# A change to a kernel

A Trainium2 kernel in raw Bass. Each change is traced through the code before it is run; then its result is given, and at the end why.

## The inputs

The reference program's inputs, by name, type and shape:

~~~text
x: float32 [6250, 256]
src: int32 [106250]
dst: int32 [106250]
L0_gnn_W_gcn: float32 [256, 64]
L0_gnn_b_gcn: float32 [64]
L0_gnn_W_out: float32 [64, 256]
L0_gnn_b_out: float32 [256]
L0_mix_w_qkv: float32 [256, 768]
L0_mix_b_qkv: float32 [768]
L0_mix_kln_g: float32 [32]
L0_mix_kln_b: float32 [32]
L0_mix_vln_g: float32 [32]
L0_mix_vln_b: float32 [32]
L0_mix_w1: float32 [256, 256]
L0_mix_b1: float32 [256]
L0_mix_w2: float32 [256, 256]
L0_mix_b2: float32 [256]
L0_ffn_Wr: float32 [256, 8]
L0_ffn_br: float32 [8]
L0_ffn_W1: float32 [8, 256, 256]
L0_ffn_b1: float32 [8, 256]
L0_ffn_g1: float32 [8, 256]
L0_ffn_be1: float32 [8, 256]
L0_ffn_m1: float32 [8, 256]
L0_ffn_v1: float32 [8, 256]
L0_ffn_W2: float32 [8, 256, 256]
L0_ffn_b2: float32 [8, 256]
L0_ffn_g2: float32 [8, 256]
L0_ffn_be2: float32 [8, 256]
L0_ffn_m2: float32 [8, 256]
L0_ffn_v2: float32 [8, 256]
L0_ffn_Wo: float32 [8, 256, 256]
L0_ffn_bo: float32 [8, 256]
L1_gnn_W: float32 [256, 256]
L1_gnn_att_src: float32 [8, 32]
L1_gnn_att_dst: float32 [8, 32]
L1_gnn_bias: float32 [256]
L1_mix_w_qkv: float32 [256, 1536]
L1_mix_w_out: float32 [512, 256]
L1_mix_b_out: float32 [256]
L1_ffn_W_gat: float32 [256, 16]
L1_ffn_att_src: float32 [4, 4]
L1_ffn_att_dst: float32 [4, 4]
L1_ffn_b_gat: float32 [16]
L1_ffn_ln_gamma: float32 [16]
L1_ffn_ln_beta: float32 [16]
L1_ffn_W1: float32 [4, 256, 512]
L1_ffn_b1: float32 [4, 512]
L1_ffn_W2: float32 [4, 512, 256]
L1_ffn_b2: float32 [4, 256]
L1_ffn_edge_index: int32 [2, 131072]
~~~

## The kernel

This version passes the check below. Parts that the changes do not touch are left out, as marked.

~~~python
import math
from contextlib import ExitStack
import concourse.bass as bass
from concourse import mybir
F32 = mybir.dt.float32
BF16 = mybir.dt.bfloat16
I32 = mybir.dt.int32
U32 = mybir.dt.uint32
ALU = mybir.AluOpType
ACT = mybir.ActivationFunctionType
AXX = mybir.AxisListType.X
ENG = mybir.EngineType
P = 128
N = 6250
D = 256
C = D // P
W = -(-N // P)
NP = W * P
TPI = 7
ITER = W // TPI
# ... lines 21 to 27 left out
PARTS = 3
GCOL = GCN + 1
GPAD = PARTS * GCOL + 1
GH, GC = 8, 32
GROW = GH * GC + GH
E0, E1 = 8, 4
# ... lines 34 to 52 left out
class Phase:
    def __init__(self, nc, tag, side="left"):
        self.nc, self.tag, self.ctx, self.sems, self.side = nc, tag, ExitStack(), [], side
# ... lines 56 to 62 left out
    def sb(self, name, shape, dt=F32):
        return self.ctx.enter_context(self.nc.sbuf_tensor(f"{self.tag}_{name}", shape, dt, side=self.side))
    def ps(self, name, shape, dt=F32):
        return self.ctx.enter_context(self.nc.psum_tensor(f"{self.tag}_{name}", shape, dt))
    def sem(self, name):
        self.sems.append(self.nc.alloc_semaphore(f"{self.tag}_{name}"))
        return self.sems[-1]
class Steps:
    def __init__(self, eng, sem, start=0):
        self.eng, self.sem, self.n = eng, sem, start
    def then(self, ins):
        ins.then_inc(self.sem, 1)
        self.n += 1
        self.eng.wait_ge(self.sem, self.n)
def rows(ap):
    return ap.rearrange("(c p) n -> p c n", p=P)
def spread(ap, n=P):
    return ap.partition_broadcast(n)
def constants(nc, R):
    with Phase(nc, "cst") as f:
        made = f.sem("made")
        row_i = f.sb("row_i", [P, P], I32)
        with nc.Block() as block:
            @block.gpsimd
            def _(g):
# ... lines 88 to 98 left out
def degrees(nc, R, A):
    BAT = 16
    TURNS = GB // (2 * BAT)
    with Phase(nc, "deg") as f:
# ... lines 103 to 121 left out
        with nc.Block() as block:
            @block.sync
            def _(s):
# ... lines 125 to 132 left out
            def _(v):
# ... lines 134 to 166 left out
            def _(a):
                a.wait_ge(cut, 1)
                for w in range(W):
                    if w:
                        a.wait_ge(signed, w)
                    a.activation(junk[:, :], dstw[:, :], ACT.Sign, bias=edge[:, w:w + 1],
# ... lines 173 to 176 left out
            def _(t):
# ... lines 178 to 180 left out
                with t.Fori(0, TURNS) as i:
# ... lines 182 to 189 left out
def ranked_tables(nc, R, tag, start, rec, nblocks, nslots, src_ix, dst_rel, wtab, perm, drow=None, places=None, packed=False):
    J = -(-nslots // P)
    with Phase(nc, tag) as f:
# ... lines 193 to 197 left out
        rank = f.sb("rank", [P, 1])
# ... lines 199 to 229 left out
        with nc.Block() as block:
            @block.gpsimd
            def _(g):
# ... lines 233 to 235 left out
                for j in range(J):
                    g.indirect_dma_start(edge[:, j] if packed else edge[:, j].rearrange("p e k -> p (e k)"), None, rec,
                                         bass.IndirectOffsetOnAxis(blk_i[:, j:j + 1], 0)).then_inc(gath[j], 16)
            @block.vector
            def _(v):
# ... lines 241 to 256 left out
                st.then(v.tensor_scalar(less[0:W, :], key[0:W, :], col[0:W, 3, 0:1], None, ALU.is_lt, ALU.add,
                                        accum_out=rank[0:W, 0:1]))
                st.then(v.tensor_scalar(move[0:W, :], R.iota[0:W, 0:W], rank[0:W, 0:1], None, ALU.is_equal))
# ... lines 260 to 306 left out
            def _(t):
# ... lines 308 to 314 left out
                if places is not None:
                    mm = t.matmul(po[0:1, 3 * W:4 * W], rank[0:W, 0:1], R.ident[0:W, 0:W], start=True, stop=True)
# ... lines 317 to 323 left out
            @block.sync
            def _(s):
                s.wait_ge(tabbed, 1)
                with nc.allow_non_contiguous_dma(reason="one number per slot, once"):
                    s.dma_start(R.wdram[0:J * P].rearrange("(j p) -> p j", p=P), win_i[:, :]).then_inc(wout, 16)
                s.wait_ge(wout, 16)
                s.dma_start(wtab[0:1, :], R.wdram[0:J * P].unsqueeze(0)).then_inc(wout, 16)
                if drow is not None:
                    s.wait_ge(short, 1)
                    s.dma_start(drow.rearrange("(j p) e -> p j e", p=P), dstb[:, :, :]).then_inc(rout, 16)
# ... lines 334 to 348 stand in the diff
        self.s_seen = f.sem("seen")
        self.s_xn, self.s_tp, self.s_xt, self.s_xr = (f.sem(n) for n in ("xn", "tp", "xt", "xr"))
    def statistics(self, v, i):
        for j in range(TPI):
            self.tile_statistics(v, i, j)
        self.aggregate(v, i)
    def tile_statistics(self, v, i, j):
        v.bn_stats(self.stats[:, j], xtile(self.R, TPI * i + j)).then_inc(self.s_stat, 1)
    def aggregate(self, v, i):
        v.wait_ge(self.s_stat, TPI * i + TPI)
# ... lines 359 to 363 left out
    def normalise(self, v, i):
        R = self.R
# ... lines 366 to 369 left out
        for j in range(TPI):
            v.tensor_scalar(self.xn[:, j], xtile(R, TPI * i + j), self.mv[:, j, 0:1], self.rstd[:, j:j + 1],
                            ALU.subtract, ALU.mult).then_inc(self.s_xn, 1)
    @staticmethod
    def turns(engine, turn):
        with engine.Fori(0, ITER - 1) as i:
# ... lines 376 to 380 left out
    def place(self, i, j):
        return j if self.sets == 1 else TPI * (i % self.sets) + j
    def scalar_copy(self, a, i, j, keep=None):
        a.wait_ge(self.s_tp, TPI * i + j + 1)
        src = self.pt[:, j % 2, 0:C * P].rearrange("p (c t) -> p c t", c=C)
        if keep is None:
            a.activation(self.xt[:, self.place(i, j)], src, ACT.Copy).then_inc(self.s_xt, 1)
            a.sem_inc(self.s_xr, 1)
            return
        a.activation(self.xt[:, self.place(i, j)], src, ACT.Copy).then_inc(self.s_xt, 1)
        place = self.R.XT[:, :, :].rearrange("p c (w t) -> p c w t", t=P)[:, :, bass.ds(keep, 1), :]
        a.activation(place.rearrange("p c a t -> p c (a t)"), src, ACT.Copy).then_inc(self.s_xr, 1)
    def tensor(self, t, i, j):
        t.wait_ge(self.s_xn, TPI * i + j + 1)
        t.wait_ge(self.s_xr, TPI * i + (j - 1 if j >= 2 else 0))
        for c in range(C):
            mm = t.transpose(self.pt[:, j % 2, c * P:(c + 1) * P], self.xn[:, j, c * P:(c + 1) * P], self.R.ident[:, :])
        mm.then_inc(self.s_tp, 1)
def table0(nc, R, A):
    with Phase(nc, "tab0") as f:
        SETS = 2
        nm = Norm(f, R, SETS)
# ... lines 403 to 405 left out
        bsum = f.sb("bsum", [PARTS, 2 * HEADS])
        bias = f.sb("bias", [PARTS, Prelude.KV])
        bpart = f.sb("bpart", [PARTS, PARTS, Prelude.KV], BF16)
        bsel = f.sb("bsel", [PARTS, Prelude.KV], BF16)
# ... lines 410 to 414 left out
        s_xd = [f.sem(f"xd{j}") for j in range(SETS * TPI)]
        wkv = Prelude.weights(R)
        G, hd = 2 * HEADS, HC0
        with nc.Block() as block:
            @block.sync
            def _(s):
                s.dma_start(wext[:, :, :], rows(A.gcn_w)).then_inc(s_w, 16)
                s.dma_start(wkv, rows(A.m0_kv)).then_inc(s_kv, 16)
                s.dma_start(bias[:, :], spread(A.m0_bkv, PARTS)).then_inc(s_kv, 16)
                for i in range(ITER):
                    for j in range(TPI):
                        n = TPI * i + j
                        s.wait_ge(nm.s_xt, n + 1)
                        s.dma_start(R.xtd[n:n + 1, :, :].rearrange("a p d -> p (a d)"),
                                    nm.xt[:, nm.place(i, j)].rearrange("p c t -> p (c t)"))\
                            .then_inc(s_xd[nm.place(i, j)], 16)
# ... lines 431 to 435 left out
                for k in range(SETS):
                    for j in range(TPI):
                        s.wait_ge(s_xd[nm.place(k, j)], 16 * ((ITER + SETS - 1 - k) // SETS))
            @block.gpsimd
            def _(g):
                for n in range(W):
                    g.wait_ge(nm.s_xn, n + 1)
                    g.tensor_tensor(R.X[:, n, :], R.X[:, n, :], nm.xn[:, n % TPI], ALU.add).then_inc(s_xa, 1)
            @block.vector
            def _(v):
# ... lines 446 to 449 left out
                def cut(i):
                    part = [tabt[:, i % 2, :, k * GCOL:k * GCOL + GCN] for k in range(PARTS)]
# ... lines 452 to 467 left out
                for i in range(ITER):
# ... lines 469 to 473 left out
                    if i == 1:
                        v.wait_ge(s_kv, 32)
                        b3 = bias[:, :].rearrange("p (g e) -> p g e", g=G)
                        st.then(v.tensor_reduce(bsum[:, :], b3, AXX, ALU.add))
                        st.then(v.tensor_scalar(bsum[:, :], bsum[:, :], 1.0 / hd, None, ALU.mult))
                        st.then(v.tensor_tensor(b3, b3, bsum[:, :].unsqueeze(2).to_broadcast([PARTS, G, hd]), ALU.subtract))
                        for k in range(PARTS):
                            st.then(v.tensor_copy(bpart[:, k], bias[:, :]))
                            if k + 1 < PARTS:
                                st.then(v.tensor_tensor(bias[:, :], bias[:, :], bpart[:, k], ALU.subtract))
                        st.then(v.tensor_scalar(R.brow[:, :], bpart[:, 0], R.ident[0:PARTS, 0:1], None, ALU.mult))
                        for k in range(1, PARTS):
                            st.then(v.tensor_scalar(bsel[:, :], bpart[:, k], R.ident[0:PARTS, k:k + 1], None, ALU.mult))
# ... lines 487 to 495 left out
            def _(a):
# ... lines 497 to 503 left out
                def normalise(i, j):
# ... lines 505 to 511 left out
                    a.activation(nm.xn[:, j], R.X[:, n, :], ACT.Identity, bias=less[:, j:j + 1],
# ... lines 513 to 516 left out
                for i in range(ITER):
                    for j in range(TPI):
                        if i >= SETS:
                            a.wait_ge(s_ep, TPI * (i - SETS) + j + 1)
                            a.wait_ge(s_xd[nm.place(i, j)], 16 * (i // SETS))
# ... lines 522 to 532 left out
            def _(t):
                t.wait_ge(s_w, 16)
                nm.tensor(t, 0, 0)
                for i in range(ITER):
                    for j in range(TPI):
                        n = TPI * i + j
                        if n + 1 < W:
                            t.wait_ge(nm.s_xt, n + 1 if j + 1 == TPI else n)
                            nm.tensor(t, *divmod(n + 1, TPI))
                        t.wait_ge(nm.s_xt, n + 1)
# ... lines 543 to 548 left out
class Prelude:
# ... lines 550 to 553 left out
    KV = 2 * HEADS * HC0
# ... lines 555 to 564 left out
    def __init__(self, f, nc, R, A):
        self.nc, self.R, self.A = nc, R, A
        self.GROUPS = Stage1.first()
        self.wkv = self.weights(R)
        at = C * self.KV
        self.kc = self.store(R, at, self.KCB * self.KROW).rearrange("p (k n) -> p k n", k=self.KCB)
        at += self.KCB * self.KROW
        self.xtb = self.store(R, at, self.XTB * C * P).rearrange("p (k c t) -> p k c t", k=self.XTB, c=C)
        at += self.XTB * C * P
        self.sq = self.store(R, at, 2 * self.KV).rearrange("p (k n) -> p k n", k=2)
        at += 2 * self.KV
        self.mid = self.store(R, at, 4 * self.HALFKV).rearrange("p (k n) -> p k n", k=4)
        assert at + 4 * self.HALFKV <= C * NP
        self.rows = f.sb("rows", [P, self.ROWS, GROUP, GPAD], BF16)
        self.hot = f.sb("hot", [P, self.HOTS, P, GROUP], BF16)
        self.count = f.sb("count", [P, P, GROUP], BF16)
        self.zero = f.sb("zero", [P, 512], BF16)
        self.ones = f.sb("oneb", [PARTS, P], BF16)[:, :]
        self.gcol = f.sb("gcol", [P, 2])
        self.vrow = f.sb("vrow", [P, 2, self.HALFKV])
        self.ssum = f.sb("ssum", [P, 2, 2 * HEADS])
        self.std = f.sb("std", [P, 2, 2 * HEADS])
        self.rs = f.sb("rs", [P, 2 * HEADS])
        self.pe = f.ps("pe", [P, 2, 512])
        self.pkv = f.ps("pkv", [P, 2, 512])
        self.pacc = f.ps("pacc", [P, 512])
        self.psv = f.ps("psv", [P, 512])
        self.s_st, self.s_made, self.s_hot, self.s_sum, self.s_acc, self.s_zero, self.s_one = (
            f.sem(n) for n in ("st", "made", "hot", "sum", "acc", "zero", "one"))
        self.s_rows = [f.sem(f"rows{b}") for b in range(self.ROWS)]
        self.s_xt = [f.sem(f"xt{k}") for k in range(self.XTB)]
        self.s_c, self.s_kvp, self.s_kc, self.s_sq, self.s_red, self.s_var, self.s_std, self.s_k1, self.s_kv = (
            f.sem(n) for n in ("c", "kvp", "kc", "sq", "red", "var", "std", "k1", "kv"))
    def windows(self, engine, q):
        _, ws = self.nc.values_load_multi_w_load_instructions(
            self.R.gwin[0:1, GROUP * q:GROUP * (q + 1)], engines=(engine,), min_val=0, max_val=W - 1,
            skip_runtime_bounds_check_because="a number of a window")
# ... lines 602 to 611 left out
    def sync(self, s):
        A = self.A
        for n in range(W):
            if n >= self.XTB:
                s.wait_ge(self.s_kvp, n - self.XTB + 1)
            s.dma_start(self.xtb[:, n % self.XTB].rearrange("p c t -> p (c t)"),
                        self.R.xtd[n:n + 1, :, :].rearrange("a p d -> p (a d)")).then_inc(self.s_xt[n % self.XTB], 16)
            if n == self.XTB - 1:
                s.dma_start(self.gcol[:, :], A.m0_kcol).then_inc(self.s_c, 16)
                for k in range(2):
                    s.dma_start(self.vrow[:, k, :], spread(A.m0_vrow[k])).then_inc(self.s_c, 16)
    def pool(self, g):
        for q in range(self.GROUPS):
# ... lines 625 to 627 left out
            for u in range(GROUP):
                t = GROUP * q + u
                g.indirect_dma_start(self.rows[:, b, u, :], None, self.R.tab0,
                                     bass.IndirectOffsetOnAxis(self.R.gsrc[:, t:t + 1], 0)).then_inc(self.s_rows[b], 16)
    def tensor(self, t):
        R = self.R
        def edges(q):
            b = q % self.ROWS
            t.wait_ge(self.s_hot, q + 1)
            t.wait_ge(self.s_rows[b], 16 * GROUP * (q // self.ROWS + 1))
            if q >= 2:
                t.wait_ge(self.s_acc, GROUP * (q - 1))
            for u in range(GROUP):
                for k in range(PARTS):
                    mm = t.matmul(self.pe[:, q % 2, u * GCOL:(u + 1) * GCOL], self.hot[:, q % self.HOTS, :, u],
                                  self.rows[:, b, u, k * GCOL:(k + 1) * GCOL], start=(k == 0), stop=(k == PARTS - 1))
            mm.then_inc(self.s_sum, 1)
        def keys(n):
            t.wait_ge(self.s_xt[n % self.XTB], 16 * (n // self.XTB + 1))
            if n >= 2:
                t.wait_ge(self.s_sq, n - 1)
                t.wait_ge(self.s_kc, 2 * (n - 1))
            for c in range(C):
                t.matmul(self.pkv[:, n % 2, :], self.xtb[:, n % self.XTB, c], self.wkv[:, c, :], start=(c == 0), stop=False)
            t.matmul(self.pkv[:, n % 2, :], self.ones, R.brow[:, :], start=False, stop=True).then_inc(self.s_kvp, 1)
        def outer(n):
            t.wait_ge(self.s_k1, n + 1)
            kc = self.kc[:, n % self.KCB]
            for b in range(self.PAIRS):
                t.matmul(self.pacc[:, b * self.VCOL:(b + 1) * self.VCOL], kc[:, b * P:(b + 1) * P],
                         kc[:, self.HALFKV + b * self.VCOL:self.HALFKV + (b + 1) * self.VCOL], start=False, stop=False,
                         skip_group_check=True)
            t.matmul(self.psv[:, 0:self.PAIRS * self.VCOL], R.ones[:, :], kc[:, self.HALFKV:self.KROW], start=(n == 0),
                     stop=(n == W - 1)).then_inc(self.s_kv, 1)
        t.wait_ge(self.s_zero, 1)
        t.matmul(self.pacc[:, :], self.zero[:, 0:P], self.zero[:, :], start=True, stop=False, skip_group_check=True)
        for n in range(W + 2):
            if n < W:
                keys(n)
            if n >= 2:
                outer(n - 2)
            for q in self.share(n) if n < W else ():
                edges(q)
# ... lines 671 to 693 left out
        R = self.R
        st = Steps(v, self.s_st)
# ... lines 696 to 774 left out
    st.then(g.affine_select(out=v, in_=v, compare_op=ALU.is_ge, fill=0.0, base=0,
                            pattern=[[-width, n], [0, width]], channel_multiplier=1))
    st.then(g.affine_select(out=v, in_=v, compare_op=ALU.is_ge, fill=0.0, base=width - 1,
                            pattern=[[width, n], [0, width]], channel_multiplier=-1))
def fold0(nc, R, A):
    with Phase(nc, "fold0") as f:
# ... lines 781 to 793 left out
        with nc.Block() as block:
            @block.sync
            def _(s):
# ... lines 797 to 801 left out
            def _(g):
                block_mask(g, Steps(g, made), diag, HC0)
            @block.vector
            def _(v):
# ... lines 806 to 822 left out
            def _(t):
# ... lines 824 to 842 left out
class RouterSort:
# ... lines 844 to 852 left out
    def __init__(self, f, nc, R, A):
        self.nc, self.R, self.A = nc, R, A
        assert 1 << self.LOG == FE and 1 << self.FREE == FB and (W - 1) % self.COUNTS == 0
        self.key = [f.sb(f"skey{k}", [P, FB]) for k in range(2)]
        self.part = f.sb("spart", [P, 1], I32)
        self.gray = f.sb("sgray", [P, 2], I32)
        self.bits = f.sb("sbits", [P, 8], I32)
        self.sign = f.sb("ssign", [P, 9])
        self.cnt = f.sb("scnt", [P, W])
        self.s_rec, self.s_part, self.s_step, self.s_piece, self.s_back, self.s_cnt, self.s_out = (
            f.sem(n) for n in ("srec", "spart", "sstep", "spiece", "sback", "scnt", "sout"))
# ... lines 864 to 945 left out
    def quarter(self, u, part, lo, hi):
        at, of = (max(part - 2, 0), 2) if self.turns(u) else (part, 4)
# ... lines 948 to 975 left out
class Stage1:
# ... lines 977 to 992 left out
        mark, at = cls.need(0), 0
# ... lines 994 to 1035 left out
    def __init__(self, f, nc, R, A):
        self.nc, self.R, self.A = nc, R, A
# ... lines 1038 to 1068 left out
        self.xn = f.sb("xn", [P, TPI, D])
        self.xt = f.sb("xt", [P, C, TOK])
# ... lines 1071 to 1088 left out
        self.s_bs, self.s_mv, self.s_var, self.s_std, self.s_xn = (f.sem(n) for n in ("bs", "mv", "var", "std", "xn"))
# ... lines 1090 to 1093 left out
        self.at = {u: k for k, u in enumerate(self.uses())}
# ... lines 1095 to 1107 left out
    def windows(self, engine, n):
        _, ws = self.nc.values_load_multi_w_load_instructions(
            self.R.gperm[0:1, TPI * n:TPI * (n + 1)], engines=(engine,), min_val=0, max_val=W - 1,
            skip_runtime_bounds_check_because="a number of a window")
# ... lines 1112 to 1121 left out
    def sync(self, s):
        A, R = self.A, self.R
# ... lines 1124 to 1136 left out
        s.dma_start(self.bg[:, :], spread(A.gcn_b)).then_inc(self.s_c, 16)
        s.dma_start(self.wr[:, :, :], rows(A.f0_wr)).then_inc(self.s_c, 16)
        s.dma_start(self.br[:, :], spread(A.f0_br)).then_inc(self.s_c, 16)
# ... lines 1140 to 1148 left out
    def pool(self, g):
        self.sort.pool(g)
        for q in range(self.GROUPS):
# ... lines 1152 to 1154 left out
            for u in range(GROUP):
                t = GROUP * (self.first() + q) + u
                g.indirect_dma_start(self.rows[:, b, u, :], None, self.R.tab0,
                                     bass.IndirectOffsetOnAxis(self.R.gsrc[:, t:t + 1], 0)).then_inc(self.s_rows[b], 16)
    def tensor(self, t):
        R = self.R
# ... lines 1161 to 1212 left out
        def logits(n):
            take("lg", n, 0)
            t.wait_ge(self.s_sa, self.free[self.at["xt", n, self.PAIRS - 1]][1])
# ... lines 1216 to 1238 left out
        def layer(c, e, l, k):
# ... lines 1240 to 1248 left out
            if e == 0 and l == 0 and k == 0:
                t.wait_ge(self.s_sa, self.free[self.at["xt", c, self.PAIRS - 1]][1])
# ... lines 1251 to 1332 left out
    def scalar(self, a):
        def arrived(what, n, k):
            a.wait_ge(self.s_side, self.at[what, n, k] + 1)
        def mixed(n, q):
            arrived("mix", n, q)
            fb, h = divmod(q, 2)
            a.activation(self.hid[:, fb, h * HALF:(h + 1) * HALF], self.side[:, 0:HALF], ACT.Gelu,
                         bias=self.R.beff[:, fb:fb + 1]).then_inc(self.s_sa, 1)
# ... lines 1341 to 1371 left out
        def hidden(c, e, l, k):
# ... lines 1373 to 1379 left out
            a.activation((self.h1, self.h2)[l][:, fb, h * HALF:(h + 1) * HALF], self.ph[:, m % 3, 0:HALF], ACT.Relu,
                         bias=self.shift[:, l, i:i + 1], scale=self.scale[:, l, i:i + 1]).then_inc(self.s_g, 1)
# ... lines 1382 to 1426 left out
    def vector(self, v):
        R = self.R
        st = Steps(v, self.s_st)
# ... lines 1430 to 1444 left out
        def add_edges(qs):
            for q in qs:
                one_hot(q + self.HOTS - 1)
                t = GROUP * (self.first() + q)
                _, ws = self.nc.values_load_multi_w_load_instructions(
                    R.gwin[0:1, t:t + GROUP], engines=(ENG.DVE,), min_val=0, max_val=W - 1,
                    skip_runtime_bounds_check_because="a count of at most W - 1 windows")
# ... lines 1452 to 1493 left out
        def deviation(n):
            v.wait_ge(self.s_std, n + 1)
            st.then(v.reciprocal(self.rstd[:, :], self.std[:, :]))
            if n:
                v.wait_ge(self.s_side, self.at["xt", n - 1, self.PAIRS - 1] + 1)
# ... lines 1499 to 1609 left out
class RouterTables:
    J = -(-(-(-(FSLOTS + TURN) // P) * P) // P)
    def __init__(self, f, nc, R):
        self.nc, self.R = nc, R
        J = self.J
        self.si = f.sb("qsi", [P, W], I32)
        self.bi = f.sb("qbi", [P, W], I32)
        self.row = f.sb("qrow", [P, 3, W])
        self.key = f.sb("qkey", [P, W])
        self.col = f.sb("qcol", [P, 4, P])
        self.rank = f.sb("qrank", [P, 1])
        self.less = f.sb("qless", [P, W])
        self.move = f.sb("qmove", [P, W])
        self.order = f.sb("qorder", [P, 3, W])
        self.named = f.sb("qnamed", [1, 2, W], I32)
        self.one = f.sb("qone", [P, W])
        self.ends = f.sb("qends", [P, W])
        self.gaps = f.sb("qgaps", [P, 2, W])
        self.slot_i = f.sb("qslot_i", [P, J], I32)
        self.slot = f.sb("qslot", [P, J])
        at = C * Stage2.KV + 2 * J * P
        self.cmp, self.mul = (Stage2.store(R, at + k * J * (W - 1), J * (W - 1)).rearrange("p (j w) -> p j w", j=J)
                              for k in range(2))
        self.win = f.sb("qwin", [P, J])
        self.blk = f.sb("qblk", [P, J])
        self.off = f.sb("qoff", [P, J])
        self.blk_i = f.sb("qblk_i", [P, J], U32)
        self.win_i = f.sb("qwin_i", [P, J], I32)
        self.edge = f.sb("qedge", [P, J, P], I32)
        self.srci = f.sb("qsrci", [P, 2, P], I32)
        self.dsti = f.sb("qdsti", [P, 2, P], I32)
        at = C * Stage2.KV
        self.srcf, self.dstf = (Stage2.store(R, at + k * J * P, J * P).rearrange("p (j e) -> p j e", e=P) for k in range(2))
        self.dstb = f.sb("qdstb", [P, J, P], BF16)
        self.src_ix = f.sb("qsrc_ix", [P, J * P], U32)
        self.dst_rel = f.sb("qdst_rel", [P, J * P], BF16)
        self.pt = f.ps("qpt", [P, 2, 512])
        self.pc = f.ps("qpc", [P, 512])
        self.po = f.ps("qpo", [P, 512])
        (self.s_made, self.s_step, self.s_keyed, self.s_columns, self.s_moved, self.s_ordered, self.s_tabbed, self.s_cut,
         self.s_split, self.s_turned, self.s_put, self.s_out, self.s_short) = (f.sem(n) for n in (
            "qmade", "qstep", "qkeyed", "qcolumns", "qmoved", "qordered", "qtabbed", "qcut", "qsplit", "qturned", "qput",
            "qout", "qshort"))
        self.s_gath = [f.sem(f"qgath{j}") for j in range(J)]
    def pool(self, g):
# ... lines 1655 to 1657 left out
        for j in range(self.J):
            g.indirect_dma_start(self.edge[:, j], None, self.R.fkeys,
                                 bass.IndirectOffsetOnAxis(self.blk_i[:, j:j + 1], 0)).then_inc(self.s_gath[j], 16)
    def keys(self, v, st):
        R, row, last = self.R, self.row, W - 1
# ... lines 1663 to 1758 left out
def table1(nc, R, A):
    EXT = GROW + GH
    KV = 2 * HEADS * HC1
    with Phase(nc, "tab1") as f:
        nm = Norm(f, R)
        wext = f.sb("wext", [P, C, EXT])
        att = f.sb("att", [P, 2, GH * GC])
        wa = f.sb("wa", [P, GH * GC])
# ... lines 1767 to 1771 left out
        s_xd = [f.sem(f"xd{j}") for j in range(TPI)]
        wkv = Stage2.weights(R)
        rt = RouterTables(f, nc, R)
        with nc.Block() as block:
            @block.sync
            def _(s):
                s.dma_start(wext[:, :, 0:GH * GC], rows(A.gat_w)).then_inc(s_w, 16)
                for k, row in enumerate((A.gat_src, A.gat_dst)):
                    s.dma_start(att[:, k, :], spread(row)).then_inc(s_w, 16)
                s.dma_start(wkv, rows(A.m1_kv)).then_inc(s_kv, 16)
                for i in range(ITER):
                    for j in range(TPI):
                        n = TPI * i + j
                        s.wait_ge(nm.s_xt, n + 1)
                        s.dma_start(R.xtd[n:n + 1, :, :].rearrange("a p d -> p (a d)"),
                                    nm.xt[:, j].rearrange("p c t -> p (c t)")).then_inc(s_xd[j], 16)
                    s.wait_ge(s_ec, 2 * TPI * (i + 1))
                    s.dma_start(R.tab1[i * TOK:(i + 1) * TOK, :].rearrange("(t p) d -> p t d", p=P),
                                R.gat[:, TPI * i:TPI * (i + 1), :]).then_inc(s_out, 16)
# ... lines 1791 to 1794 left out
                for j in range(TPI):
                    s.wait_ge(s_xd[j], 16 * ITER)
            @block.gpsimd
            def _(g):
# ... lines 1799 to 1802 left out
            def _(v):
# ... lines 1804 to 1843 left out
            def _(a):
                def taken(i, j):
                    n = TPI * i + j
                    a.wait_ge(s_ep, n + 1)
                    a.activation(R.gat[:, n, :], pext[:, n % 2, 0:GROW], ACT.Copy).then_inc(s_ec, 1)
                    a.activation(R.adl[:, n, 0:GH], pext[:, n % 2, GROW:EXT], ACT.Copy).then_inc(s_ec, 1)
                nm.scalar_root(a, 0)
                for i in range(ITER):
                    for j in range(TPI):
                        if i:
                            a.wait_ge(s_ep, TPI * (i - 1) + j + 1)
                            a.wait_ge(s_xd[j], 16 * i)
# ... lines 1856 to 1862 left out
            def _(t):
                nm.tensor(t, 0, 0)
                for i in range(ITER):
                    for j in range(TPI):
                        n = TPI * i + j
                        if n + 1 < W:
                            t.wait_ge(nm.s_xt, n + 1 if j + 1 == TPI else n)
                            nm.tensor(t, *divmod(n + 1, TPI))
                        t.wait_ge(nm.s_xt, n + 1)
# ... lines 1872 to 1889 left out
class Stage2:
# ... lines 1891 to 1898 left out
    KV = 2 * HEADS * HC1
# ... lines 1900 to 1911 left out
    def __init__(self, f, nc, R, A):
        self.nc, self.R, self.A = nc, R, A
        self.wkv = self.weights(R)
        at = C * self.KV
# ... lines 1916 to 1957 left out
            f.sem(n) for n in ("st", "count", "lm", "d0", "e0", "a0", "zero"))
# ... lines 1959 to 1967 left out
        self.s_xt = [f.sem(f"xt{k}") for k in range(self.XTB)]
        self.s_kvp, self.s_kc, self.s_sq, self.s_red, self.s_var, self.s_std, self.s_rs, self.s_k1, self.s_kv = (
            f.sem(n) for n in ("kvp", "kc", "sq", "red", "var", "std", "rs", "k1", "kv"))
    def windows(self, engine, q):
        _, ws = self.nc.values_load_multi_w_load_instructions(
            self.R.gwin[0:1, GROUP * q:GROUP * (q + 1)], engines=(engine,), min_val=0, max_val=W - 1,
            skip_runtime_bounds_check_because="a number of a window")
# ... lines 1975 to 1982 left out
    def sync(self, s):
        def dst_rows(q):
# ... lines 1985 to 1987 left out
            s.dma_start(self.bc[:, q % self.BCB], spread(row)).then_inc(self.s_bc[q % self.BCB], 16)
        def features(n):
# ... lines 1990 to 1993 left out
            s.dma_start(self.xtb[:, n % self.XTB].rearrange("p c t -> p (c t)"),
                        self.R.xtd[n % W:n % W + 1, :, :].rearrange("a p d -> p (a d)")).then_inc(self.s_xt[n % self.XTB], 16)
# ... lines 1996 to 2010 left out
    def pool(self, g):
        block_mask(g, Steps(g, self.s_mask), self.diag, HC1)
        for q in range(self.GROUPS):
# ... lines 2014 to 2016 left out
            for u in range(GROUP):
                t = GROUP * q + u
                g.indirect_dma_start(self.rows[:, b, u, :], None, self.R.tab1,
                                     bass.IndirectOffsetOnAxis(self.R.gsrc[:, t:t + 1], 0)).then_inc(self.s_rows[b], 16)
    def tensor(self, t):
        R = self.R
# ... lines 2023 to 2045 left out
        def keys(n, b):
            half, c = divmod(b, C)
            if b == 0:
                t.wait_ge(self.s_xt[n % self.XTB], 16 * (n // self.XTB + 1))
# ... lines 2050 to 2081 left out
        def mix(n):
            m = W + n
            t.wait_ge(self.s_xt[m % self.XTB], 16 * (m // self.XTB + 1))
# ... lines 2085 to 2112 left out
    def scalar(self, a):
        R = self.R
        def turned(q):
# ... lines 2116 to 2118 left out
            a.activation(self.far[:, q % 2], self.bc[:, q % self.BCB], ACT.Abs, bias=self.pcol[:, 0:1]).then_inc(self.s_far, 1)
# ... lines 2120 to 2122 left out
            a.activation(self.hott[:, q % self.HOTT].rearrange("p u e -> p (u e)"), self.far[:, q % 2], ACT.Relu,
                         bias=self.pcol[:, 1:2], scale=-1.0).then_inc(self.s_tt, 1)
# ... lines 2125 to 2157 left out
        a.activation(R.gat[:, :, self.FEAT:GROW], self.z0[:, :, :], ACT.Exp).then_inc(self.s_e0, 1)
# ... lines 2159 to 2161 left out
        for q in range(self.GROUPS):
            n, b = divmod(q, self.STEP)
# ... lines 2164 to 2170 left out
    def vector(self, v):
        R = self.R
        st = Steps(v, self.s_st)
# ... lines 2174 to 2207 left out
        def add(q, ws):
            for u in range(GROUP):
# ... lines 2210 to 2212 left out
                aw = R.gat[:, bass.ds(ws[u], 1), :].rearrange("p a d -> p (a d)")
# ... lines 2214 to 2265 left out
        st.then(v.tensor_tensor(z0, R.gat[:, :, self.FEAT:GROW], adst, ALU.add))
        st.then(v.tensor_tensor(adst, adst, lm, ALU.subtract))
        for k in range(PARTS):
            st.then(v.tensor_copy(self.adl[:, :, k, :], R.adl[:, :, :]))
            if k + 1 < PARTS:
# ... lines 2271 to 2279 left out
        a4 = R.gat[:, :, 0:self.FEAT].rearrange("p t (h c) -> p t h c", h=GH)
        st.then(v.tensor_tensor(a4, a4, R.gat[:, :, self.FEAT:GROW].unsqueeze(3).to_broadcast([P, W, GH, GC]), ALU.mult))
        one_hot(4)
        for q in range(self.GROUPS):
            n, b = divmod(q, self.STEP)
            ws = self.windows(ENG.DVE, q)
# ... lines 2286 to 2290 left out
                spread_of_keys(n - 1)
                variance(n - 1)
            if b == 1 and 1 <= n <= W:
                weigh_values(n - 1)
            if q >= self.FOLD:
                fold(q - self.FOLD)
            if 0 <= q - self.MIX - 1 < W:
                mixed(q - self.MIX - 1)
def router_table(nc, R, A):
# ... lines 2300 to 2311 stand in the diff
        pl = f.ps("pl", [P, 512])
        s_w, s_st, s_l, s_e, s_ready, s_o, s_red, s_b, s_g = (
            f.sem(n) for n in ("w_", "st", "l", "e", "ready", "o", "red", "b", "g"))
        s_rank, s_slots, s_m, s_p = (f.sem(n) for n in ("rank", "slots", "m", "p"))
        with nc.Block() as block:
            @block.sync
            def _(s):
                s.dma_start(R.frank[0:1, :], R.named[:, W:2 * W]).then_inc(s_rank, 16)
                s.dma_start(w[:, :, 0:FX], rows(A.r_w)).then_inc(s_w, 16)
                for k, row in enumerate((A.r_src, A.r_dst)):
                    s.dma_start(att[:, k, :], spread(row)).then_inc(s_w, 16)
                for k, row in enumerate((A.r_b, A.r_gam, A.r_bet)):
                    s.dma_start(R.gbias[:, k, :], spread(row)).then_inc(s_g, 16)
                s.dma_start(R.fperm[0:1, :], R.named[:, 0:W]).then_inc(s_slots, 16)
# ... lines 2326 to 2340 stand in the diff
                def scaled(i):
                    if i >= ITER:
                        return
                    a = R.gat[:, TPI * i:TPI * (i + 1), 0:GH * GC].rearrange("p t (h c) -> p t h c", c=GC)
                    d = den[:, TPI * i:TPI * (i + 1), :]
                    v.tensor_tensor(a, a, d.unsqueeze(3).to_broadcast([P, TPI, GH, GC]), ALU.mult).then_inc(s_m, 1)
                def aggregated(i):
                    v.wait_ge(s_p, i + 1)
                    nm.statistics(v, i)
                def rates(i):
# ... lines 2351 to 2361 left out
                for c in range(C):
                    for k in range(2):
                        st.then(v.tensor_tensor(wa[:, :], w[:, c, 0:FX], att[:, k, :], ALU.mult))
                        o = FX + k * FH
                        st.then(v.tensor_reduce(w[:, c, o:o + FH], wa[:, :].rearrange("p (h c) -> p h c", h=FH), AXX,
# ... lines 2367 to 2371 left out
                for i in range(ITER):
# ... lines 2373 to 2375 left out
                    if i + 2 < ITER:
                        aggregated(i + 2)
                    v.wait_ge(s_l, TPI * i + TPI)
                    p3 = pl[:, 0:TPI * EXT].rearrange("p (t e) -> p t e", e=EXT)
                    v.tensor_copy(R.racc[:, TPI * i:TPI * (i + 1), 0:FROW], p3[:, :, 0:FROW]).then_inc(s_e, 1)
                    v.tensor_copy(R.rdst[:, TPI * i:TPI * (i + 1), 0:FH], p3[:, :, FROW:EXT]).then_inc(s_e, 1)
                    if i == 0:
                        st.then(v.memset(R.racc[:, :, FROW:], 0.0))
                v.wait_ge(s_e, 2 * ITER)
# ... lines 2385 to 2396 stand in the diff
                    g.wait_ge(s_m, i + 1)
                    x = R.X[:, TPI * i:TPI * (i + 1), :]
                    g.tensor_tensor(x, x, R.gat[:, TPI * i:TPI * (i + 1), 0:GH * GC], ALU.add).then_inc(s_p, 1)
                g.wait_ge(s_red, 1)
                g.partition_all_reduce(R.rmax[:, :], gm[:, :], P, bass.bass_isa.ReduceOp.max)
            @block.scalar
            def _(a):
                def normalise(i, j):
                    if i >= ITER:
                        return
                    n = TPI * i + j
                    a.wait_ge(nm.s_rstd, i + 1)
                    if i:
                        a.wait_ge(nm.s_tp, n - TPI + 1)
                    a.activation(nm.xn[:, j], R.X[:, n, :], ACT.Identity, bias=less[:, j:j + 1],
                                 scale=nm.rstd[:, j:j + 1]).then_inc(nm.s_xn, 1)
# ... lines 2413 to 2426 stand in the diff
                            normalise(i + 1, j - 2)
                    for j in range(TPI - 2, TPI):
# ... lines 2429 to 2445 stand in the diff
    HOTB = 6
    HOTT = 3
    BCB = 6
    SUMB = 3
    LATE = 12
    PARTB = 4
    GROUPS = FSLOTS // GROUP
    FEAT = FH * FC
    HB = HID1 // P
    UNIT = 4
    START = 23
    K = E1
# ... lines 2458 to 2460 left out
    def __init__(self, f, nc, R, A, out):
        self.nc, self.R, self.A, self.out = nc, R, A, out
        self.w1 = f.sb("w1", [P, E1, C, HID1])
        self.w2 = f.sb("w2", [P, E1, self.HB, D])
        self.b1 = f.sb("b1", [P, E1, self.HB])
# ... lines 2466 to 2473 left out
        self.part = f.sb("part", [P, self.PARTB, GROUP, PARTS, FROW], BF16)
        self.adr = f.sb("adr", [P, W, PARTS, 2 * FH], BF16)
# ... lines 2476 to 2480 left out
        self.ones = f.sb("ones", [PARTS, P], BF16)
# ... lines 2482 to 2494 left out
        self.pad = f.ps("pad", [P, GROUP, PARTS, 2 * FH])
        self.px = f.ps("px", [P, 2, 512])
        self.py = f.ps("py", [P, 2, 512])
        self.s_st, self.s_count, self.s_lm, self.s_d0, self.s_e0, self.s_a0, self.s_bias = (
            f.sem(n) for n in ("st", "count", "lm", "d0", "e0", "a0", "bias"))
# ... lines 2500 to 2505 left out
        self.s_w = [f.sem(f"w{e}") for e in range(E1)]
# ... lines 2507 to 2510 left out
    def plan(self):
# ... lines 2512 to 2516 left out
        pairs = [(u, e) for u in range(len(self.units)) for e in range(E1)]
# ... lines 2518 to 2527 left out
        self.steps = [[] for _ in range(Q)]
# ... lines 2529 to 2531 left out
        self.batch, self.item, self.kept, self.place = {}, {}, [], {}
        self.freed, self.count_kept, self.final, moved = [], {}, [0] * len(self.units), 0
        self.final_at = [0] * len(self.units)
        for g in range(Q):
            for what, pair, k in self.steps[g]:
# ... lines 2537 to 2541 left out
                if g < self.ready[self.judge(u)] + 2:
                    used = [self.place[x] for x in self.kept if self.ready[self.judge(x[0])] + 2 >= g]
                    slot = next(x for x in range(W) if x not in used)
                    self.kept.append((u, e, k))
                    self.place[u, e, k] = slot
# ... lines 2547 to 2564 left out
    def ranked(self, engine, r, n, top=W - 1):
        _, ws = self.nc.values_load_multi_w_load_instructions(
            self.R.fperm[0:1, r:r + n], engines=(engine,), min_val=0, max_val=top,
            skip_runtime_bounds_check_because="a number of a window")
        return ws
    def windows(self, engine, q):
        _, ws = self.nc.values_load_multi_w_load_instructions(
            self.R.rwin[0:1, GROUP * q:GROUP * (q + 1)], engines=(engine,), min_val=0, max_val=W - 1,
            skip_runtime_bounds_check_because="a number of a window")
# ... lines 2574 to 2581 left out
    def pool(self, g):
        for q in range(self.GROUPS):
# ... lines 2584 to 2586 left out
            for u in range(GROUP):
                t = GROUP * q + u
                g.indirect_dma_start(self.rows[:, b, u, :], None, self.R.tabr,
                                     bass.IndirectOffsetOnAxis(self.R.rsrc[:, t:t + 1], 0)).then_inc(self.s_rows[b], 16)
    def tensor(self, t):
        R = self.R
        def scores(q):
            if q >= self.GROUPS:
                return
            ws = self.windows(ENG.PE, q)
# ... lines 2597 to 2601 left out
            for u in range(GROUP):
                mm = t.matmul(self.pad[:, u].rearrange("p k h -> p (k h)"), self.hott[:, q % self.HOTT, u],
                              self.adr[:, bass.ds(ws[u], 1), :, :].rearrange("p a k h -> p (a k h)"),
# ... lines 2605 to 2653 left out
    def scalar(self, a):
        R = self.R
        def turned(q):
# ... lines 2657 to 2659 left out
            a.activation(self.far[:, q % 2], self.bc[:, q % self.BCB], ACT.Abs, bias=self.pcol[:, 0:1]).then_inc(self.s_far, 1)
# ... lines 2661 to 2663 left out
            a.activation(self.hott[:, q % self.HOTT].rearrange("p u e -> p (u e)"), self.far[:, q % 2], ACT.Relu,
                         bias=self.pcol[:, 1:2], scale=-1.0).then_inc(self.s_tt, 1)
# ... lines 2666 to 2670 left out
        def gelu(pair, half):
# ... lines 2672 to 2676 left out
            for i in range(2):
                fb = 2 * half + i
                a.wait_ge(self.s_h, 2 * self.batch[pair, half] + i + 1)
                a.activation(self.hid[:, m % 2, fb, 0:n * P], self.px[:, i, 0:n * P], ACT.Gelu,
                             bias=self.b1[:, e, fb:fb + 1]).then_inc(self.s_g, 1)
# ... lines 2682 to 2717 left out
    def vector(self, v):
        R = self.R
        K, U, FX = self.K, self.UNIT, self.FEAT
        st = Steps(v, self.s_st)
# ... lines 2722 to 2834 left out
        def take(pair, j, ws):
# ... lines 2836 to 2839 left out
            if (u, e, j) in self.place:
                if self.moved:
                    v.wait_ge(self.s_x, self.moved)
                v.tensor_copy(store(self.place[u, e, j]), y).then_inc(self.s_take, 1)
# ... lines 2844 to 2889 left out
        for q in range(self.GROUPS):
# ... lines 2891 to 2901 left out
            of = {}
# ... lines 2903 to 2919 left out
    def sync(self, s):
        A, R = self.A, self.R
        def dst_rows(q):
# ... lines 2923 to 2927 left out
            s.dma_start(self.bc[:, q % self.BCB], spread(row)).then_inc(self.s_bc[q % self.BCB], 16)
# ... lines 2929 to 2935 left out
        def finished(u):
            r, n = self.units[u]
            s.wait_ge(self.s_x, self.final[u])
            if r + n < W:
                ws = self.ranked(ENG.SP, r, n, W - 2)
                for j in range(n):
                    s.dma_start(whole[:, bass.ds(ws[j], 1), :], R.X[:, bass.ds(ws[j], 1), :]).then_inc(self.s_out, 16)
# ... lines 2943 to 2956 left out
    R = Shared()
    R.tab0 = nc.dram_tensor("tab0", [NP, GPAD], BF16).ap()
    R.tab1 = nc.dram_tensor("tab1", [NP, GROW], F32).ap()
    R.tabr = nc.dram_tensor("tabr", [NP, FROW], F32).ap()
    R.xtd = nc.dram_tensor("xtd", [W, P, C * P], F32).ap()
    R.fkeys = nc.dram_tensor("fkeys", [FB, P], I32).ap()
    R.drow = nc.dram_tensor("drow", [-(-(GSLOTS + TURN) // P) * P, P], BF16).ap()
    R.wdram = nc.dram_tensor("wdram", [16 * P], I32).ap()
    R.named = nc.dram_tensor("named", [1, 2 * W], I32).ap()
    R.rsrcd = nc.dram_tensor("rsrcd", [P, -(-(FSLOTS + TURN) // P) * P], U32).ap()
    R.rdreld = nc.dram_tensor("rdreld", [P, -(-(FSLOTS + TURN) // P) * P], BF16).ap()
    R.drowr = nc.dram_tensor("drowr", [-(-(FSLOTS + TURN) // P) * P, P], BF16).ap()
    GT, FT = -(-(GSLOTS + TURN) // P) * P, -(-(FSLOTS + TURN) // P) * P
    with Phase(nc, "all") as f, ExitStack() as late:
        R.ident = f.sb("ident", [P, P])
        R.identb = f.sb("identb", [P, P], BF16)
        R.iota = f.sb("iota", [P, P])
        R.ones = f.sb("ones", [P, P])
        R.mask = f.sb("mask", [P, W])
        R.X = f.sb("X", [P, W, D])
        R.XT = f.sb("XT", [P, C, NP])
        R.weff = f.sb("weff", [P, C, D])
        R.beff = f.sb("beff", [P, C])
        R.fstart = f.sb("fstart", [P, W])
        R.gmaxa = f.sb("gmaxa", [P, GH])
# ... lines 2982 to 3013 left out
                R.frank = g.sb("frank", [1, W], I32)
# ... lines 3015 to 3019 left out
                R.b2p = g.sb("b2p", [PARTS, E1 * D], BF16)
# ... lines 3021 to 3023 left out
def kernel(**inputs):
# ... lines 3025 to 3037 left out
    given = dict(
# ... lines 3039 to 3058 left out
        f1_b2=g["L1_ffn_b2"],
    )
    nc = bacc.Bacc("TRN2", target_bir_lowering=False, num_devices=1)
    arrays, A = {}, Shared()
# ... lines 3063 to 3065 left out
        A.__dict__[name] = nc.dram_tensor(f"in_{name}", a.shape, mybir.dt.from_np(a.dtype), kind="ExternalInput").ap()
# ... lines 3067 to 3070 left out
~~~

## The check

Each version is built for the chip and then run in the instruction-level simulator with its race detector on. The run must end, and the outputs must be finite and agree with the reference within bounds. A version can fail by a data race, a semaphore race, a deadlock, NaN or inf, wrong values, a read of memory that it has not written, or a refusal by the build. The simulator fills memory that was never written with NaN and refuses most reads of bytes that still belong to an earlier tile.

## Change 1, to the kernel above

~~~diff
--- before.py
+++ after.py
@@ -334,15 +334,16 @@
                     s.wait_ge(rout, 16)
                 s.wait_ge(wout, 32)
 class Norm:
-    def __init__(self, f, R, sets=1):
+    def __init__(self, f, R, sets=1, small=False):
         self.R, self.sets = R, sets
         self.stats = f.sb("stats", [P, TPI, 6])
         self.mv = f.sb("mv", [P, TPI, 2])
         self.var = f.sb("var", [P, TPI])
         self.std = f.sb("std", [P, TPI])
         self.rstd = f.sb("rstd", [P, TPI])
-        self.xn = f.sb("xn", [P, TPI, D])
-        self.xt = f.sb("xt", [P, sets * TPI, C, P])
+        if not small:
+            self.xn = f.sb("xn", [P, TPI, D])
+            self.xt = f.sb("xt", [P, sets * TPI, C, P])
         self.pt = f.ps("pt", [P, 2, 512])
         self.s_stat, self.s_mv, self.s_var, self.s_std, self.s_rstd = (
             f.sem(n) for n in ("stat", "mv", "var", "std", "rstd"))
@@ -2300,12 +2301,15 @@
     FX = FH * FC
     EXT = FX + 2 * FH
     with Phase(nc, "rtab") as f:
-        nm = Norm(f, R)
+        nm = Norm(f, R, ITER, small=True)
+        nm.xn = f.sb("xn", [P, TPI, D])
+        nm.xt = R.gat[:, :, 0:D].rearrange("p w (c t) -> p w c t", c=C)
+        s_xd = f.sem("xd")
         w = f.sb("w", [P, C, EXT])
         att = f.sb("att", [P, 2, FX])
         wa = f.sb("wa", [P, FX])
         den = R.gat[:, :, GH * GC:GROW]
-        bias = R.gat[0:PARTS, 0:E1, 0:D]
+        bias = f.sb("bias", [PARTS, E1, D])
         b2p = R.b2p[:, :].rearrange("p (e d) -> p e d", e=E1)
         less = f.sb("less", [P, TPI])
         gm = f.sb("gm", [P, FH])
@@ -2326,15 +2330,24 @@
                 s.dma_start(R.rwin[0:1, :], R.wdram[0:RouterTables.J * P].unsqueeze(0)).then_inc(s_slots, 16)
                 s.dma_start(R.rsrc[:, :], R.rsrcd).then_inc(s_slots, 16)
                 s.dma_start(R.rdrel[:, :], R.rdreld).then_inc(s_slots, 16)
-                s.wait_ge(s_p, 1)
-                s.dma_start(bias, spread(A.f1_b2, PARTS)).then_inc(s_b, 16)
+                s.dma_start(bias[:, :, :], spread(A.f1_b2, PARTS)).then_inc(s_b, 16)
+                s.wait_ge(s_rank, 16)
                 for i in range(ITER):
+                    _, at = nc.values_load_multi_w_load_instructions(
+                        R.frank[0:1, TPI * i:TPI * (i + 1)], engines=(ENG.SP,), min_val=0, max_val=W - 1,
+                        skip_runtime_bounds_check_because="a rank of a window")
+                    for j in range(TPI):
+                        s.wait_ge(nm.s_xt, TPI * i + j + 1)
+                        place = R.XT[:, :, :].rearrange("p c (w t) -> p c w t", t=P)[:, :, bass.ds(at[j], 1), :]
+                        s.dma_start(place.rearrange("p c a t -> p c (a t)"), nm.xt[:, nm.place(i, j)])\
+                            .then_inc(s_xd, 16)
                     s.wait_ge(s_e, 2 * i + 1)
                     s.dma_start(R.tabr[TOK * i:TOK * (i + 1), :].rearrange("(t p) d -> p t d", p=P),
                                 R.racc[:, TPI * i:TPI * (i + 1), 0:FROW]).then_inc(s_o, 16)
                 s.wait_ge(s_slots, 64)
                 s.wait_ge(s_g, 48)
                 s.wait_ge(s_o, 16 * ITER)
+                s.wait_ge(s_xd, 16 * W)
             @block.vector
             def _(v):
                 st = Steps(v, s_st)
@@ -2385,12 +2398,12 @@
                 st.then(v.tensor_reduce(gm[:, :], R.racc[:, :, FX:FROW].rearrange("p t h -> p h t"), AXX, ALU.max))
                 v.sem_inc(s_red, 1)
                 v.wait_ge(s_b, 16)
-                st.then(v.tensor_copy(b2p, bias))
+                st.then(v.tensor_copy(b2p, bias[:, :, :]))
                 st.then(v.tensor_scalar(wa[0:PARTS, 0:1], R.ident[0:PARTS, 0:1], 1.0, None, ALU.subtract))
                 st.then(v.tensor_scalar(wa[0:PARTS, 1:2], R.ident[0:PARTS, 2:3], -1.0, None, ALU.mult))
                 for k in range(2):
-                    st.then(v.scalar_tensor_tensor(bias, b2p, wa[0:PARTS, k:k + 1], bias, ALU.mult, ALU.add))
-                    st.then(v.tensor_copy(b2p, bias))
+                    st.then(v.scalar_tensor_tensor(bias[:, :, :], b2p, wa[0:PARTS, k:k + 1], bias[:, :, :], ALU.mult, ALU.add))
+                    st.then(v.tensor_copy(b2p, bias[:, :, :]))
             @block.gpsimd
             def _(g):
                 for i in range(ITER):
@@ -2413,14 +2426,9 @@
                 nm.scalar_root(a, 0)
                 for j in range(TPI):
                     normalise(0, j)
-                a.wait_ge(s_rank, 16)
                 for i in range(ITER):
-                    _, at = nc.values_load_multi_w_load_instructions(
-                        R.frank[0:1, TPI * i:TPI * (i + 1)], engines=(ENG.Activation,), min_val=0, max_val=W - 1,
-                        skip_runtime_bounds_check_because="a rank of a window")
-                    a.wait_ge(s_l, TPI * i)
                     for j in range(TPI):
-                        nm.scalar_copy(a, i, j, at[j])
+                        nm.scalar_copy(a, i, j)
                         if j == 0 and i + 1 < ITER:
                             nm.scalar_root(a, i + 1)
                         if j >= 2:
@@ -2429,17 +2437,20 @@
                         normalise(i + 1, j)
             @block.tensor
             def _(t):
+                nm.tensor(t, 0, 0)
                 t.wait_ge(s_ready, 1)
-                with t.Fori(0, ITER) as i:
-                    nm.tensor(t, i, 0)
-                    t.wait_ge(s_e, 2 * i)
+                for i in range(ITER):
                     for j in range(TPI):
-                        if j + 1 < TPI:
-                            nm.tensor(t, i, j + 1)
-                        t.wait_ge(nm.s_xt, TPI * i + j + 1)
+                        n = TPI * i + j
+                        if n + 1 < W:
+                            t.wait_ge(nm.s_xt, n + 1 if j + 1 == TPI else n)
+                            nm.tensor(t, *divmod(n + 1, TPI))
+                        t.wait_ge(nm.s_xt, n + 1)
+                        if j == 0 and i:
+                            t.wait_ge(s_e, 2 * i)
                         for c in range(C):
-                            mm = t.matmul(pl[:, j * EXT:(j + 1) * EXT], nm.xt[:, j, c], w[:, c, :], start=(c == 0),
-                                          stop=(c == C - 1))
+                            mm = t.matmul(pl[:, j * EXT:(j + 1) * EXT], nm.xt[:, nm.place(i, j), c], w[:, c, :],
+                                          start=(c == 0), stop=(c == C - 1))
                         mm.then_inc(s_l, 1)
 class Stage3:
     ROWS = 10
~~~

### Trace

1. The hunks in order.
 - `Norm` gains `small`, which omits its `xn` and `xt` buffers.
 - In `router_table`, `nm.xn` is allocated separately, `nm.xt` becomes a view of `R.gat[:, :, 0:D]`, there is a new semaphore `xd`, and `bias` becomes its own tensor.
 - The sync engine drops `wait_ge(s_p, 1)`, loads ranks, issues 49 copies from `nm.xt` to `R.XT`, and waits for `s_xd`.
 - The vector engine's `bias` operands use the new tensor.
 - The scalar engine loses its rank wait, rank load, `s_l` wait and second copy.
 - The tensor engine's `Fori` becomes an unrolled pipeline with one transpose ahead.

2. Shapes and slots. W = ceil(6250/128) = 49, TPI = 7, ITER = 7, D = 256, C = 2, GH*GC = 256, GROW = 264. The view is `[128, 49, 2, 128]`. With `sets` = 7, `place(i, j)` gives 7*(i % 7)+j: 0 for (0,0), 24 for (3,3), 48 for (6,6). Each tile has its own slot, and none is reused. Float32 source and view match; `R.tab1` is F32 and is filled by a copy DMA from `R.gat` on sync. Columns 256 to 263, which are `den`, lie outside the view.

3. Space. Old `xt` took 7*256*4 = 7168 bytes per partition. New `bias` takes 4*256*4 = 4096 bytes. The total falls by 3072 bytes. PSUM allocations are unchanged.

4. Can the scalar write into `R.gat` overtake the old contents? GpSimd reads tile group i in `g.tensor_tensor(x, x, R.gat[...], ALU.add).then_inc(s_p, 1)`. Its `R.gat` input comes from the vector multiply that increments `s_m`. `aggregated(i)` waits for `s_p >= i + 1` before statistics. These lead to `s_rstd >= i + 1`, then `normalise`, `s_xn`, the transpose, `s_tp`, and only then `scalar_copy`. For n = 24 the group is 3: `s_p >= 4` precedes its statistics. Groups 4 and later touch other rows. Every old access to the written bytes is behind this chain, so the alias closes.

5. Who reads `nm.xt`? PE waits `t.wait_ge(nm.s_xt, n + 1)`; sync waits `TPI * i + j + 1`. The increment is attached to `a.activation(self.xt[...])`, so it marks completion. At n = 0, 24 and 48 the waits are 1, 25 and 49. Slots are never rewritten in this phase, which is why removing `a.wait_ge(s_l, TPI * i)` leaves no overwrite of a weight tile.

6. Transpose banks. Without `keep`, `a.sem_inc(self.s_xr, 1)` stands alone. The Trainium skill's PSUM page says a sequencer-only increment does not prove that a preceding engine instruction finished. Does PE lean on it? Before tile n+1 it waits for `s_xt` at n, or n+1 when j is 6. At n = 0, tile 1 uses untouched bank 1, wait 0. At n = 1, tile 2 reuses bank 0 last read by tile 0, wait 1. At n = 6, tile 7 has j = 0 and reuses bank 0 of tile 6, wait 7. At n = 24 (j = 3), tile 25 uses bank 0, last used by tile 23, wait 24. At n = 47 tile 48 uses bank 0, last tile 46, wait 47. The activation's completion covers every reuse. The early `s_xr` is harmless.

7. The `pl` bank. Vector waits for `s_l` at 7i+7, then makes two copies out, each incrementing `s_e`. PE waits `s_e >= 2*i` at j = 0 before the first matmul of group i: 2 for i = 1, 6 for i = 3, 12 for i = 6. The transpose ahead goes to `pt`, a different bank. Groups within `pl` finish both c steps before the next `start`, so clearing bits loses no open partial sum.

8. Can the transpose ahead form a cycle? At n = 6, PE transposes tile 7 before matmul 6. That needs `s_xn >= 8`, from `normalise(1, 0)`, which scalar issues at i = 0, j = 2. It needs `s_rstd >= 2`. Vector's `rates` calls are left out. In the old version scalar also had to pass `normalise(1, 0)` before its copy of tile 6, while vector's `s_l >= 7` needed that copy. A version that runs therefore provides `s_rstd` 2 before that vector wait, and the diff leaves vector's loop order alone. `s_xt >= 7` needs the copy of tile 6, whose transpose PE issued at n = 5. No cycle. At n = 48 the guard `n + 1 < W` stops the lookahead.

9. First trip before `s_ready`. PE runs `nm.tensor(t, 0, 0)`, waiting for `s_xn >= 1`. That needs scalar's root and vector's statistics; PE previously issued nothing before `s_ready`, so the vector path up to `s_ready` cannot depend on PE, and the normalise path needs no PE result since `if i:` skips `s_tp` for group 0. The weight matmul remains after `s_ready`.

10. Reuse of `nm.xn`. Scalar waits for `s_tp >= n - TPI + 1`: for n = 7 it is 1, for n = 24 it is 18, for n = 48 it is 42. The increment sits on the second transpose. The skill's TensorE page states that matmuls complete in program order, so both reads are done.

11. Sync rank load. `R.frank` is written by the first DMA, `.then_inc(s_rank, 16)`; sync waits 16 before loading, and is the engine named in `engines=(ENG.SP,)`. Last load is entries 42 to 48, in bounds. Stage3 issues sync DMAs with `bass.ds(ws[j], 1)` too, so a register offset there is expressible.

12. The new copy's operands. Source is `[128, 2, 128]`; destination has the same shape, partition in dim 0, c stepping 6272 elements inside the row of 12544. For at = 48, the run ends at 6272. Runs are 512 bytes, and both ends are SBUF. Nothing crosses partitions in a later dim. The ranks address distinct windows, so 49 unordered DMAs write disjoint bytes, provided that `frank` is a permutation, as its old use required.

13. Completion. All 49 copies share `s_xd`. Could increments of later DMAs meet an earlier count? The only wait is for 16*49 = 784, the total, so it can be met only by all of them. It stands before the phase ends.

14. Could sync hold someone up? Its `s_xt` waits precede `s_e >= 2i+1`. The producers of both, scalar and vector, do not wait for `s_xd` or `s_o` in printed lines. The `bias`, `w` and slot DMAs are all issued before the loop, so `s_b`, `s_w` and `s_slots` are available.

15. `bias` ownership. It no longer occupies `R.gat[0:3, 0:4]`, so dropping `s_p >= 1` removes no needed order. That separation is required, because `xt` tiles 0 to 3 now occupy the old place. The DMA fills `[3, 4, 256]`, vector waits `s_b >= 16`, and all rewritten operands start at partition 0 with unchanged dtypes.

16. Weighing. The riskiest new access is scalar's write over `R.gat`; `v.wait_ge(s_p, i + 1)` ahead of the statistics closes it. The second risk, the early `s_xr`, closes on PE's `s_xt` wait. The allocation of `R.racc` is left out, and nothing printed conflicts. The forecast is a pass.

Verdict before the run: it passes the check (chance of passing: 86 in 100).

### Result

The version passed the check.

## Why change 1 passed

A near version failed with a data race:

~~~text
PsumBankConflict: PSUM bank conflict (core 0): PE WRITE(rtab_pt) and the earlier Activation READ(rtab_pt) both use PSUM bank 0, partitions 0-31, and nothing orders them: the earlier instruction is Activation instruction #2502 and engine PE is only synchronized with Activation instructions through #2500.
Prior Instruction I-61973 : ACT Activation wait:S[rtab_tp]>=7 out=[dt.float32@gat_sum_set+1584:[[12936, 128], [1, 256]]] in=[dt.float32@rtab_pt_set:[[1024, 128], [1, 256]], 0, 1, 0] func=ActivationFunctionType.Copy  update:S[rtab_xt]++1
[cut]
~~~

From that version to this one:

~~~diff
--- before.py
+++ after.py
@@ -2444,4 +2444,5 @@
                         n = TPI * i + j
                         if n + 1 < W:
+                            t.wait_ge(nm.s_xt, n + 1 if j + 1 == TPI else n)
                             nm.tensor(t, *divmod(n + 1, TPI))
                         t.wait_ge(nm.s_xt, n + 1)
~~~

The PSUM banks of `nm.pt` were the place where the near version broke. Hunk 5 turns `nm.scalar_copy(a, i, j, at[j])` into `nm.scalar_copy(a, i, j)`. `s_xr` then no longer comes from a second activation but from the detached `a.sem_inc(self.s_xr, 1)`. By the Trainium skill's PSUM page, such an increment does not show that the activation before it has finished.

Hunk 6 transposes one tile ahead across a group boundary. At n = 6, tile 7 (j = 0) writes bank 0, the bank of tile 6 (j = 6). The line `t.wait_ge(nm.s_xt, n + 1 if j + 1 == TPI else n)` waits for 7, and that count is attached to the copy of tile 6. Inside a group the wait for n repeats the previous trip's `t.wait_ge(nm.s_xt, n + 1)`, so only the boundary case adds order.

The near version lacks that line. PE reaches tile 7 with `s_xt` known only to 6. Its message names the copy waiting for `rtab_tp` >= 7, writing `gat` at 1584 = 6 * 264 and reading `rtab_pt` bank 0, which is tile 6. The PE write is not printed in full; it is likely tile 7's transpose. The old loop transposed (i, 0) only after the `s_xt` wait of the preceding group's last matmul.

On a chip. No chip run of this version is shown, and a pass in the simulator leaves that open.

The trace in hindsight. The forecast was right. Step 6 decided it: it saw that `s_xr` can be early, and computed "wait 7" for tile 7 on tile 6's bank, exactly the order the near version loses. Step 16 ranked the write over `R.gat` first; the near run shows the bank reuse was at least as exposed. Steps 8 and 9 rested partly on left-out vector lines (`rates` and the path to `s_ready`), and step 14 on left-out scalar and vector lines. The pass settles in the check the doubts about a deadlock, the `R.gat` alias, the register-addressed sync copies and the space.

To carry over. When transposes are moved ahead across a group boundary, check that each reuse of a PSUM bank waits for a count that proves the activation that last read it complete, as a semaphore attached to that activation does. A separate `sem_inc` after that activation does not count unless the scalar engine has waited for the activation or drained before it, and the boundary trip needs its own count because j restarts at 0 and, with TPI odd, the last tile of a group and the first of the next use the same bank.
